# A change to a kernel

A Trainium2 kernel in raw Bass. Each change is traced through the code before it is run; then its result is given, and at the end why.

## The inputs

The reference program's inputs, by name, type and shape:

~~~text
x: float32 [4, 512, 256]
ctx_1024: float32 [4, 512, 256]
L0_attn_W_in: float32 [1024, 256]
L0_attn_conv_w: float32 [512, 4]
L0_attn_conv_b: float32 [512]
L0_attn_W_xproj: float32 [33, 512]
L0_attn_A_log: float32 [16]
L0_attn_D_param: float32 [512]
L0_attn_W_out: float32 [256, 512]
L0_xattn_ig_kernel: float32 [768, 4]
L0_xattn_ig_bias: float32 [4]
L0_xattn_fg_kernel: float32 [768, 4]
L0_xattn_fg_bias: float32 [4]
L0_xattn_outnorm_weight: float32 [4, 64]
L0_ffn_gate_w: float32 [256, 8]
L0_ffn_w1: float32 [8, 256, 1024]
L0_ffn_w2: float32 [8, 1024, 256]
L0_ffn_w3: float32 [8, 256, 1024]
~~~

## The kernel

This version passes the check below. Parts that the changes do not touch are left out, as marked.

~~~python
from contextlib import ExitStack
import concourse.bass as bass
from concourse import mybir
F32 = mybir.dt.float32
F32R = mybir.dt.float32r
BF16 = mybir.dt.bfloat16
I32 = mybir.dt.int32
ALU = mybir.AluOpType
ACT = mybir.ActivationFunctionType
AX_X = mybir.AxisListType.X
RMAX = bass.bass_isa.ReduceOp.max
P = 128
B, S, D = 4, 512, 256
T = B * S
NQ = S // P
NT = T // P
# ... lines 17 to 30 left out
REGION = T + P
ROW = D + 4
WCOLS = 2 * KD * F + (F // P) * D
SURE = 2 * T // P // 2
# ... lines 35 to 55 left out
def decoder_kernel(nc, x, xT, ctx, ctxT, w_inT, conv_w, conv_b, w_xT, a_log, d_param, w_outT, gate_k, gate_b,
                   outnorm, router_w, w_exp, out):
    slots = nc.dram_tensor("slots", [(E * REGION) + P, ROW], F32).ap()
    total = nc.dram_tensor("total", [T + P, D], F32).ap()
    yscan = nc.dram_tensor("scan_out", [P, B, NJ, S], F32).ap()
    coef = nc.dram_tensor("scan_coef", [S, 3 * B * NS], F32).ap()
    with ExitStack() as stack:
# ... lines 63 to 67 left out
        xcol = sb("xcol", KD * T)[:, :].rearrange("p (k t) -> p k t", k=KD)
        n1, n2, n3, n4 = KD * 2 * DI + 4 * 516 + 2 * S, NT * H * DV + KD * T, NJ * T, 3 * WCOLS
# ... lines 70 to 113 left out
        assert at[0] <= NT * H * DV + KD * T, at
        at = [0]
        vaug = carve(region2, at, (NT, H, DV))
        ctxc = carve(region2, at, (KD, T))
        at = [0]
        xc = carve(region3, at, (NJ, T))
# ... lines 120 to 126 left out
        tot_at = NJ * T - 2 * NQ * H * DV
# ... lines 128 to 130 left out
        zs = carve(region4, at, (NJ, T))
# ... lines 132 to 143 left out
        def wslot(off):
            return bigr[:, bass.ds(off, 2 * WCOLS)]
# ... lines 146 to 150 left out
        yout = carve(region1, at, (2, D))
# ... lines 152 to 157 left out
        assert at[0] <= NJ * T, at
# ... lines 159 to 242 left out
        assert at[0] <= KD * T
# ... lines 244 to 249 left out
        whole, leading, lead, lead128 = (sb(n, 1) for n in ("whole", "leading", "lead", "lead128"))
# ... lines 251 to 273 left out
        rid = sb("rid", 2, I32)
# ... lines 275 to 387 left out
        fb_dma, fb_step, fb_gate, fb_out = (sem(f"fallback_{n}") for n in ("dma", "step", "gate", "out"))
# ... lines 389 to 404 left out
        shift_done, fin_done, out_done = sem("shift_done"), sem("fin_done"), sem("out_done")
# ... lines 406 to 415 left out
        def bc(ap, axis, shape):
            return ap.unsqueeze(axis).to_broadcast(shape)
# ... lines 418 to 428 left out
        def _(sp):
# ... lines 430 to 454 left out
            sp.dma_start(total[T:T + P, :], padrow[:, 0:D]).then_inc(total_set, 16)
# ... lines 456 to 469 left out
            def residual(u):
                first, n = UNITS[u]
                sp.wait_ge(x2_done, u + 1)
                sp.dma_start(total[first * P:(first + n) * P, :].rearrange("(i p) d -> p i d", p=P),
                             xtok[:, first:first + n, 0:D]).then_inc(total_set, 16)
            sp.dma_start(wstage, w_exp[0]).then_inc(w_loaded, 16)
            for u in range(2):
                residual(u)
            sp.wait_ge(w_ready, 1)
            sp.dma_start(wstage, w_exp[1]).then_inc(w_loaded, 16)
            for u in range(2, len(UNITS)):
                residual(u)
            sp.wait_ge(scattered, 16 * 2 * EARLY)
            sp.dma_start(fxg, slots[0:P, :]).then_inc(first_loaded, 16)
            sp.wait_ge(scattered, 16 * 2 * LEAD)
            sp.dma_start(xg[:, 0], slots[P:2 * P, :]).then_inc(xg_loaded[0], 16)
            sp.wait_ge(tables_done, 1)
            npair = sp.value_load(tab_n[0:1, 0:1], min_val=SURE, max_val=NB // 2)
            slot = sp.value_load(tab_slot[0:1, 1:2], min_val=0, max_val=E * REGION)
            sp.wait_ge(last_scattered, 16 * 2 * (NT - LEAD))
            sp.dma_start(xg[:, 1], slots[bass.ds(slot, P), :]).then_inc(xg_loaded[1], 16)
            sp.wait_ge(events_done, 1)
            events = sp.value_load(tab_n[0:1, 2:3], min_val=2, max_val=E)
            def regroup(g, s):
                if not isinstance(g, int) or g >= 2:
                    sp.wait_ge(turned, 2 * g - 2)
                    sp.sem_inc(sp_gate, 1)
                sp.wait_ge(mid_done, 2 * g + 2)
                for c in range(NC):
                    sp.dma_start(hgrp[CH * c:CH * (c + 1), s].rearrange("p a q r -> p (a q r)"),
                                 hmid[:, s, c].rearrange("p q r -> p (q r)")).then_inc(grouped[s], 16)
            def expert_of(n):
                return sp.value_load(tab_ev[0:1, bass.ds(n, 1)], min_val=0, max_val=E - 1)
            def load_up(e, half):
                part = slice(half * UP_PART, (half + 1) * UP_PART)
                sp.dma_start(wstage[:, part], w_exp[bass.ds(e, 1)].squeeze(0)[:, part]).then_inc(w_up_loaded, 16)
            def load_down(e):
                sp.dma_start(wstage[:, ACT_PART:], w_exp[bass.ds(e, 1)].squeeze(0)[:, ACT_PART:]).then_inc(w_down_loaded, 16)
            def event_of(g):
                return sp.value_load(tab_event[0:1, bass.ds(g, 1)], min_val=1, max_val=E - 1)
            def load_ahead(g):
                begun = sp.value_load(tab_load[0:1, bass.ds(g, 1)], min_val=0, max_val=7)
                far = not isinstance(g, int) or g > 3
                with sp.If(begun > 0):
                    for n in range(2 if far else 1):
                        with sp.If((begun & (1 << n)) > 0):
                            event = event_of(g - (n + 1))
                            e = expert_of(event + 2)
                            sp.wait_ge(w_low_up, 2 * event + n)
                            load_up(e, n)
                    if far:
                        with sp.If((begun & 4) > 0):
                            event = event_of(g - 3)
                            e = expert_of(event + 2)
                            sp.wait_ge(w_ready, event + 2)
                            load_down(e)
            sp.wait_ge(y_sent[1], 16)
            regroup(0, 0)
            regroup(1, 1)
            with sp.If(events > 2):
                sp.wait_ge(w_ready, 2)
                e = expert_of(2)
                for half in range(2):
                    load_up(e, half)
            regroup(2, 0)
            with sp.If(events > 2):
                load_down(expert_of(2))
            load_ahead(2)
            def pair(p):
                regroup(2 * p - 1, 1)
                load_ahead(2 * p - 1)
                regroup(2 * p, 0)
                load_ahead(2 * p)
            all_pairs(sp, pair)
            for s in range(2):
                for landed, count in ((xg_loaded[s], 16 * npair + 16), (y_sent[s], 16 * npair + 16 * s)):
                    sp.wait_ge(landed, count)
                    sp.sem_inc(sp_gate, 1)
            def rows_of(t, u):
                first, n = ENDS[u]
                return t[first * P:(first + n) * P, :].rearrange("(i p) d -> p i d", p=P)
# ... lines 551 to 556 stand in the diff
        def scan_step_by_step(pool):
            n = [0]
            def link(ins):
                n[0] += 1
                ins.then_inc(fb_step, 1)
                pool.wait_ge(fb_step, n[0])
            dst = coef.rearrange("(q p) (w b n) -> w b p q n", p=P, w=3, b=B)
            for w, src in enumerate((abar[:, :, 0:NS], bbar, xdbl[:, :, NS:2 * NS])):
                for b in range(B):
                    pool.dma_start(dst[w, b], src.rearrange("p (q b) n -> p b q n", b=B)[:, b]).then_inc(fb_dma, 16)
            pool.wait_ge(fb_dma, 16 * 3 * B)
            for item in ("gcT", "lbT", "rbT", ("laT", 0), ("laT", 1), ("raT", 0), ("raT", 1)):
                wait_drained(pool, item)
            for q in range(NQ - 1):
                wait_filled(pool, ("S", q))
            for b in range(B):
                wait_filled(pool, ("M1", b))
                wait_filled(pool, ("M2", b))
            pool.wait_ge(hst_done, 1)
            link(pool.memset(fb_h, 0.0))
            per = 4
            base = n[0]
            ops = 9
            with pool.Fori(0, S // per) as it:
                pool.dma_start(fb_c, coef.rearrange("(c s) w -> c (s w)", s=per)[bass.ds(it, 1), :]
                               .squeeze(0).partition_broadcast(P)).then_inc(fb_dma, 16)
                pool.wait_ge(fb_dma, 16 * 3 * B + 16 * (it + 1))
                for s in range(per):
                    done = [it * (per * ops) + (base + s * ops)]
                    def step(ins):
                        done[0] = done[0] + 1
                        ins.then_inc(fb_step, 1)
                        pool.wait_ge(fb_step, done[0])
                    c = fb_c[:, s * 3 * B * NS:(s + 1) * 3 * B * NS].rearrange("p (w b n) -> p w b n", w=3, b=B)
                    full = [P, B, NJ, NS]
                    xs = xc.rearrange("p j (b t) -> p b j t", b=B)[:, :, :, bass.ds(it * per + s, 1)].to_broadcast(full)
                    step(pool.tensor_tensor(fb_h, fb_h, bc(c[:, 0], 2, full), ALU.mult))
                    step(pool.tensor_tensor(fb_t, xs, bc(c[:, 1], 2, full), ALU.mult))
                    step(pool.tensor_tensor(fb_h, fb_h, fb_t, ALU.add))
                    pool.sem_inc(fb_gate, 1)
                    step(pool.tensor_scalar(fb_h, fb_h, CLIP, -CLIP, ALU.min, ALU.max))
                    step(pool.tensor_tensor(fb_t, fb_h, bc(c[:, 2], 2, full), ALU.mult))
                    for w in (8, 4):
                        step(pool.tensor_tensor(fb_t[:, :, :, 0:w], fb_t[:, :, :, 0:w], fb_t[:, :, :, w:2 * w], ALU.add))
                    step(pool.tensor_tensor(fb_t[:, :, :, 0:2], fb_t[:, :, :, 0:2], fb_t[:, :, :, 2:4], ALU.add))
                    step(pool.tensor_tensor(fb_y[:, :, :, s:s + 1], fb_t[:, :, :, 0:1], fb_t[:, :, :, 1:2], ALU.add))
                pool.sem_inc(fb_gate, 1)
                pool.dma_start(yscan.rearrange("p b j t -> p (b j) t")[:, :, bass.ds(it * per, per)],
                               fb_y.rearrange("p b j t -> p (b j) t")).then_inc(fb_out, 16)
                pool.wait_ge(fb_out, 16 * (it + 1))
            pool.dma_start(yx[:, 0:B, :], yscan.rearrange("p b j t -> p b (j t)")).then_inc(fb_out, 16)
            pool.wait_ge(fb_out, 16 * (S // per + 1))
        @block.gpsimd
        def _(pool):
            count = [0]
            def link(ins):
                count[0] += 1
                ins.then_inc(pool_step, 1)
                pool.wait_ge(pool_step, count[0])
            def keep(ap, pattern, base, cm, op=ALU.is_ge, fill=0.0, out=None):
                link(pool.affine_select(out=out if out is not None else ap, in_=ap, pattern=pattern, compare_op=op,
                                        fill=fill, base=base, channel_multiplier=cm))
            link(pool.memset(ident[:, :], 0.0))
            keep(ident[:, :], [[-1, P]], 0, 1, ALU.not_equal, 1.0)
            link(pool.memset(wxT[:, :, NX:], 0.0))
            link(pool.tensor_tensor(twofold, ident[:, 0:NX], ident[:, P // 2:P // 2 + NX], ALU.add))
            link(pool.memset(ones[:, :], 1.0))
            keep(ones[:, :], [[1, P]], 0, -1, out=tri[:, :])
            keep(tri[:, :].rearrange("p (c t) -> p c t", t=CH), [[-CH, NC], [0, CH]], 0, 1,
                 out=tri32[:, :].rearrange("p (c t) -> p c t", t=CH))
            keep(ones[:, :], [[-1, P]], -1, 1, out=behind)
            keep(behind.rearrange("p (c t) -> p c t", t=CH), [[CH, NC], [0, CH]], CH - 1, -1,
                 out=rest[:, :].rearrange("p (c t) -> p c t", t=CH))
            for r in range(NC - 1):
                keep(tri[:, :], [[0, P]], -CH * (r + 1), 1, out=since[:, r * P:(r + 1) * P])
            keep(ones[:, 0:NC - 1], [[-CH, NC - 1]], 0, 1, out=mask_la[:, :])
            keep(mask_la[:, :], [[CH, NC - 1]], CH - 1, -1)
            keep(ones[:, 0:NC - 1], [[-CH, NC - 1]], -CH, 1, out=mask_ra[:, :])
            link(pool.memset(ones16[:, :], 1.0))
            keep(ones16[:, :], [[1, P]], 0, -1, ALU.is_gt, out=before16[:, :])
# ... lines 637 to 647 left out
            link(pool.iota(padrow[:, D:D + 1], [[0, 1]], base=T, channel_multiplier=1, allow_small_or_imprecise_dtypes=True))
# ... lines 649 to 695 left out
            def scatter(tiles, g):
# ... lines 697 to 701 left out
                for i in tiles:
                    for k in range(2):
                        pool.indirect_dma_start(
                            out=slots, out_offset=bass.IndirectOffsetOnAxis(ap=pos[:, k, i:i + 1], axis=0),
                            in_=xtok[:, i, :], in_offset=None).then_inc(scattered if i < LEAD else last_scattered, 16)
            def low_weights(first, n):
                for k in range(first, first + n):
                    part = slice(k * WPART, (k + 1) * WPART)
                    pool.tensor_tensor(lo_of(slot_at[0])[:, part], wstage[:, part], hi_of(slot_at[0]).bitcast(F32)[:, part],
                                       ALU.subtract).then_inc(w_lo, 1)
            pool.wait_ge(w_hi, 1)
            low_weights(0, WPARTS)
            pool.wait_ge(w_lo, WPARTS)
            pool.sem_inc(w_ready, 1)
            rsqrt(NQ * H)
            head_weights(0)
            rsqrt(NQ)
            rsqrt(NQ * H)
            head_weights(1)
            rsqrt(NQ)
            scatter(range(0, 2), 0)
            rsqrt(NQ * H)
            scatter(range(2, 3), 0)
            head_weights(2)
            scatter(range(3, 4), 0)
            rsqrt(NQ)
            scatter(range(NQ, NQ + 2), 1)
            late = UNITS[B - 1][1]
            rsqrt(late * H)
            rsqrt((NQ - late) * H, late * H)
            scatter(range(NQ + 2, 2 * NQ), 1)
            rsqrt(late)
            rsqrt(NQ - late, late)
            scatter(range(2 * NQ, 3 * NQ), 2)
            scatter(range(3 * NQ, NT), 3)
            pool.wait_ge(total_set, 16 * (1 + len(UNITS)))
            wait_drained(pool, "fy")
            pool.indirect_dma_start(out=total, out_offset=bass.IndirectOffsetOnAxis(ap=frid[:, 0:1], axis=0),
                                    in_=fyout, in_offset=None, compute_op=ALU.add).then_inc(y_sent[1], 16)
            pool.wait_ge(w_hi, 2)
            pool.wait_ge(events_done, 1)
            for n in range(LO_PARTS):
                part = slice(n * WCOLS // LO_PARTS, (n + 1) * WCOLS // LO_PARTS)
                pool.tensor_tensor(lo_of(slot_at[1])[:, part], wstage[:, part], hi_of(slot_at[1]).bitcast(F32)[:, part],
                                   ALU.subtract).then_inc(w_lo, 1)
            pool.wait_ge(w_lo, WPARTS + LO_PARTS)
            e = pool.value_load(tab_ev[0:1, 1:2], min_val=1, max_val=E - 1)
            with pool.If(e > 1):
                pool.dma_start(wstage, w_exp[bass.ds(e, 1)].squeeze(0)).then_inc(w_again, 16)
                pool.wait_ge(w_again, 16)
                pool.tensor_tensor(hi_of(slot_at[1]), wstage, bc(zero[:, 0], 1, [P, WCOLS]), ALU.add).then_inc(w_step, 1)
                pool.wait_ge(w_step, 1)
                pool.tensor_tensor(lo_of(slot_at[1]), wstage, hi_of(slot_at[1]).bitcast(F32), ALU.subtract).then_inc(w_step, 1)
                pool.wait_ge(w_step, 2)
            pool.sem_inc(w_low_up, 1)
            pool.sem_inc(w_ready, 1)
            def event_of(g):
                return pool.value_load(tab_event[0:1, bass.ds(g, 1)], min_val=1, max_val=E - 1)
            def next_off(g):
                return pool.value_load(tab_noff[0:1, bass.ds(g, 1)], min_val=0, max_val=max(slot_at))
            def low_up(g):
                event, off = event_of(g), next_off(g)
                pool.wait_ge(w_hi, event + 2)
                pool.sem_inc(pool_gate, 1)
                for half in range(2):
                    part = slice(half * UP_PART, (half + 1) * UP_PART)
                    pool.tensor_tensor(lo_of(off)[:, part], wstage[:, part], hi_of(off).bitcast(F32)[:, part],
                                       ALU.subtract).then_inc(w_low_up, 1)
            def split_down(g):
                event, off = event_of(g), next_off(g)
                pool.wait_ge(w_low_up, 2 * event + 1)
                pool.wait_ge(w_down_loaded, 16 * event)
                pool.wait_ge(down_done, 2 * g)
                pool.sem_inc(pool_gate, 1)
                pool.tensor_tensor(hi_of(off)[:, ACT_PART:], wstage[:, ACT_PART:], bc(zero[:, 0], 1, [P, WCOLS - ACT_PART]),
                                   ALU.add).then_inc(w_rest, 1)
                pool.wait_ge(w_rest, event)
                pool.sem_inc(pool_gate, 1)
                pool.tensor_tensor(lo_of(off)[:, ACT_PART:], wstage[:, ACT_PART:], hi_of(off).bitcast(F32)[:, ACT_PART:],
                                   ALU.subtract).then_inc(w_ready, 1)
            def send_block(g, s):
                pool.wait_ge(y_sent[1 - s], 8 * (g + s) if s else 8 * g + 16)
                pool.wait_ge(yout_done, g + 1)
# ... lines 785 to 790 stand in the diff
                for s in range(2):
                    g = 2 * p + s
                    if isinstance(g, int) and g == 0:
                        continue
                    if not isinstance(g, int) or g >= 2:
                        send_block(g - 2, s)
                        with pool.If(begins(g - 1)):
                            split_down(g - 1)
                    with pool.If(begins(g)):
                        low_up(g)
            pair(0)
            pair(1)
            all_pairs(pool, pair)
# ... lines 804 to 809 stand in the diff
        def _(act):
            def conv_in(n):
                j = n % NJ
                wait_filled(act, ("xp", n))
                if n == 0:
                    act.wait_ge(ld_taps, 16 * 2)
                if n >= CBUFS:
                    act.wait_ge(xc_done, n - CBUFS + 1)
                act.activation(cbuf[:, n % CBUFS], ps(("xp", n))[:, :], ACT.Identity, bias=convb[:, j:j + 1],
                               scale=convw[:, j, TAPS - 1:TAPS]).then_inc(tap_done, 1)
            def gate_in(n):
                b, j = divmod(n, NJ)
                wait_filled(act, ("z", n))
                drain(("z", n), act.activation(zs[:, j, b * S:(b + 1) * S], ps(("z", n))[:, :], ACT.Silu))
            def conv_out(n):
                b, j = divmod(n, NJ)
                act.wait_ge(conv_done, n + 1)
                act.activation(xc[:, j, b * S:(b + 1) * S], cbuf[:, n % CBUFS], ACT.Silu).then_inc(xc_done, 1)
            def input_sums(b):
                wait_filled(act, ("xdT", b))
                if b:
                    wait_filled(act, ("xd", b - 1))
                drain(("xdT", b), act.copy(xdT, ps(("xdT", b))[:, :]))
            def by_tokens(b):
                for q in range(NQ):
                    i = NQ * b + q
                    wait_filled(act, ("xt", i))
                    drain(("xt", i), act.copy(xct(b, q), ps(("xt", i))[:, :]))
            for n in range(B * NJ):
                if n % NJ == 2 and n > NJ:
                    input_sums(n // NJ - 1)
                    by_tokens(n // NJ - 1)
                conv_in(n)
                if n < GATES_LAST:
                    gate_in(n)
                if n:
                    conv_out(n - 1)
            for n in range(GATES_LAST, B * NJ):
                gate_in(n)
                if n == GATES_LAST + 1:
                    conv_out(B * NJ - 1)
            input_sums(B - 1)
            act.wait_ge(ld_small, 16 * 6)
            act.activation(aneg, alog[:, :], ACT.Exp).then_inc(exp_done, 1)
            act.wait_ge(vmin_done, 1)
            act.activation(expv, horner, ACT.Exp).then_inc(exp_done, 1)
            by_tokens(B - 1)
            act.wait_ge(dtA_done, 1)
            act.activation(abar[:, :, 0:NS], dtA[:, :, 0:NS], ACT.Exp).then_inc(exp_done, 1)
            def cum(item, h):
                return ps(item)[:, h * 256:(h + 1) * 256].rearrange("p (i n) -> p i n", n=NS)
            wait_filled(act, "cumB")
            act.activation(ediff[:, 0:2], ps("cumB")[:, :].rearrange("p (r i n) -> p r i n", r=2, n=NS),
                           ACT.Exp).then_inc(cumexp_done, 1)
            wait_filled(act, "cumC")
            act.activation(ediff[:, 2], cum("cumC", 0), ACT.Exp).then_inc(cumexp_done, 1)
            act.activation(wt[:, :, 0:NS], cum("cumC", 1), ACT.Exp).then_inc(cumexp_done, 1)
            wait_filled(act, "cumD")
            act.activation(la[:, :, 3 * NS:4 * NS], cum("cumD", 0), ACT.Exp).then_inc(cumexp_done, 1)
            drain("cumD", act.activation(dec, ps("cumD")[:, 256:256 + NQ], ACT.Exp))
            wait_filled(act, "cumA")
            act.activation(lb[:, :, 0:NS], cum("cumA", 0), ACT.Exp, scale=-1.0).then_inc(cumexp_done, 1)
            act.activation(rb[:, :, 0:NS], cum("cumA", 0), ACT.Exp).then_inc(cumexp_done, 1)
            act.activation(rc[:, :, 0:NS], cum("cumA", 1), ACT.Exp).then_inc(cumexp_done, 1)
            for item, dst in (("abT", hst[:, 0]), (("raT", 0), raT[:, 0]), (("raT", 1), raT[:, 1]), ("lbT", lbT), ("rbT", rbT),
                              ("gcT", gcT), (("laT", 0), laT[:, 0]), (("laT", 1), laT[:, 1])):
                wait_filled(act, item)
                src = ps(item)[:, :]
                drain(item, act.copy(dst, src if item == "abT" else src.rearrange("p (q t) -> p q t", t=P)))
            act.wait_ge(scan_checked, 1)
            clipped = act.value_load(bad[0:1, 0:1], min_val=0, max_val=1)
            with act.If(clipped < 1):
                for j in range(NJ):
                    for b in range(B):
                        wait_filled(act, ("y", b, j))
                        act.sem_inc(y_ready, 1)
            with act.If(clipped > 0):
                for j in range(NJ):
                    for b in range(B):
                        wait_filled(act, ("y", b, j))
# ... lines 890 to 999 left out
            def slot_of(g):
                return act.value_load(tab_slot[0:1, bass.ds(g, 1)], min_val=0, max_val=E * REGION)
            def load_rows(g, s):
# ... lines 1003 to 1006 left out
                act.dma_start(xg[:, s], slots[bass.ds(slot, P), :]).then_inc(xg_loaded[s], 16)
# ... lines 1008 to 1010 left out
            def high_turned(g, u):
                act.wait_ge(turned, 2 * g + (u + 1))
                if not isinstance(g, int) or g:
                    act.wait_ge(down_done, 2 * g + (u - 1))
                act.copy(hTh[:, u], bank[4 + u][:, :].rearrange("p (c t) -> p c t", t=P)).then_inc(hTh_done, 1)
            def high_up(g):
                with act.If(act.value_load(tab_first[0:1, bass.ds(g, 1)], min_val=0, max_val=1) > 0):
                    event = act.value_load(tab_event[0:1, bass.ds(g, 1)], min_val=1, max_val=E - 1)
                    off = act.value_load(tab_noff[0:1, bass.ds(g, 1)], min_val=0, max_val=max(slot_at))
# ... lines 1020 to 1023 left out
            def pair(p):
                for s in range(2):
                    g = 2 * p + s
                    silu(g, 0)
                    if isinstance(g, int) and g == 0:
# ... lines 1029 to 1059 left out
        def _(dve):
# ... lines 1061 to 1143 left out
                    ins = dve.tensor_copy(hst[:, 0], ps(("S", 0))[:, :])
                else:
                    ins = dve.scalar_tensor_tensor(hst[:, q], hst[:, q - 1], dec[:, q:q + 1], ps(("S", q))[:, :],
                                                   ALU.mult, ALU.add)
# ... lines 1148 to 1172 left out
            def ask(var, add, at=0):
                asked[0] += 1
                n = var.shape[1]
                if isinstance(add, float):
# ... lines 1177 to 1263 left out
            rend = ps("R")[:, :].rearrange("p (q b n) -> p q b n", q=NQ, b=B)
# ... lines 1265 to 1489 left out
            def row_meta(g, s):
# ... lines 1491 to 1498 left out
                chain(dve.tensor_scalar(first, xg[:, s, D + 1:D + 2], eblk[:, bass.ds(g, 1)], None, ALU.is_equal))
                if isinstance(g, int) and g == 0:
# ... lines 1501 to 1573 left out
            def keep_meta(g, s):
                dve.wait_ge(meta_done, g + 1)
                if not isinstance(g, int) or g >= 2:
# ... lines 1577 to 1585 left out
            def turn(g, s, u):
                if u == 0:
                    dve.wait_ge(grouped[s], 32 * (g - s) + 64)
                if not isinstance(g, int) or g:
# ... lines 1590 to 1596 left out
            def weigh(g, s, down_in=6):
                dve.wait_ge(meta_kept, g + 1)
                if not isinstance(g, int) or g >= 2:
                    dve.wait_ge(y_sent[s], 8 * (g - s) + 16 * s)
                dve.tensor_copy(rid[:, s:s + 1], kept[:, s, 0:1]).then_inc(rid_done, 1)
                dve.wait_ge(rid_done, g + 1)
                dve.wait_ge(down_done, 2 * g + 2)
                dve.tensor_scalar(yout[:, s], bank[down_in][:, 0:D], kept[:, s, 1:2], None, ALU.mult).then_inc(yout_done, 1)
            def pair(p):
                for s in range(2):
                    g = 2 * p + s
                    if isinstance(g, int) and g == 0:
# ... lines 1609 to 1622 left out
                    if not isinstance(g, int) or g >= 2:
# ... lines 1624 to 1644 left out
        def _(pe):
# ... lines 1646 to 1703 left out
            def total(item, h, left, last=False):
# ... lines 1705 to 1710 left out
            total("cumB", 0, since[:, 0:P])
            total("cumB", 1, since[:, P:2 * P], True)
            claim("cumC")
            total("cumC", 0, since[:, 2 * P:3 * P])
            total("cumC", 1, behind, True)
            claim("cumD")
            total("cumD", 0, rest[:, :])
# ... lines 1718 to 1723 left out
            total("cumA", 0, tri32[:, :])
            total("cumA", 1, tri[:, :], True)
# ... lines 1726 to 2008 left out
            def turn_rows(g, s):
                pe.wait_ge(xg_loaded[s], 8 * (g - s) + 16)
                if isinstance(g, int) and g == 0:
# ... lines 2012 to 2049 left out
            def up(g, s, u, off):
                pe.wait_ge(xgT_done, g + 1)
                if not isinstance(g, int) or g:
# ... lines 2053 to 2060 left out
            def down(g, u, off, high, low, into=6):
                pe.wait_ge(hTh_done, 2 * g + (u + 1))
                pe.wait_ge(hTl_done, 2 * g + (u + 1))
                if into == 6 and u == 0 and (not isinstance(g, int) or g):
# ... lines 2065 to 2076 left out
            def event_of(g):
                return pe.value_load(tab_event[0:1, bass.ds(g, 1)]) & (E - 1)
            def offset_of(event):
                return ((event & 1) * (slot_at[1] - slot_at[0]) + slot_at[0]).with_bounds(min_val=0, max_val=max(slot_at))
            def pair(p):
                for s in range(2):
                    g = 2 * p + s
                    if isinstance(g, int) and g == 0:
# ... lines 2085 to 2096 left out
                    if isinstance(g, int) and g == 1:
# ... lines 2098 to 2115 left out
def kernel(**inputs):
# ... lines 2117 to 2120 left out
    x, ctx = (a[k].reshape(T, D) for k in ("x", "ctx_1024"))
    w1, w3 = (a[k].reshape(E, KD, P, F).transpose(0, 2, 1, 3).reshape(E, P, KD * F) for k in ("L0_ffn_w1", "L0_ffn_w3"))
    w2 = a["L0_ffn_w2"].reshape(E, F // P, P, D).transpose(0, 2, 1, 3).reshape(E, P, (F // P) * D)
    laid = {
        "x": x, "xT": x.T, "ctx": ctx, "ctxT": ctx.T,
        "w_inT": a["L0_attn_W_in"].T, "conv_w": a["L0_attn_conv_w"], "conv_b": a["L0_attn_conv_b"].reshape(NJ, P).T,
        "w_xT": a["L0_attn_W_xproj"].T, "a_log": a["L0_attn_A_log"], "d_param": a["L0_attn_D_param"].reshape(NJ, P).T,
        "w_outT": a["L0_attn_W_out"].T,
        "gate_k": np.concatenate([a["L0_xattn_ig_kernel"], a["L0_xattn_fg_kernel"]], axis=1),
        "gate_b": np.concatenate([a["L0_xattn_ig_bias"], a["L0_xattn_fg_bias"]]),
        "outnorm": a["L0_xattn_outnorm_weight"].reshape(D), "router_w": a["L0_ffn_gate_w"],
        "w_exp": np.concatenate([w1, w3, w2], axis=2),
# ... lines 2133 to 2139 left out
    args.append(nc.dram_tensor("out", (T, D), F32, kind="ExternalOutput").ap())
# ... lines 2141 to 2143 left out
~~~

## The check

Each version is built for the chip and then run in the instruction-level simulator with its race detector on. The run must end, and the outputs must be finite and agree with the reference within bounds. A version can fail by a data race, a semaphore race, a deadlock, NaN or inf, wrong values, a read of memory that it has not written, or a refusal by the build. The simulator fills memory that was never written with NaN and refuses most reads of bytes that still belong to an earlier tile.

## Change 1, to the kernel above

~~~diff
--- before.py
+++ after.py
@@ -551,6 +551,7 @@
             for u, (first, n) in enumerate(ENDS):
                 sp.dma_start(ya[:, first:first + n, :], rows_of(total, u)).then_inc(y_back[u], 16)
             for u, (first, n) in enumerate(ENDS):
+                sp.wait_ge(fb_out, 16)
                 sp.wait_ge(fin_done, u + 1)
                 sp.dma_start(rows_of(out, u), ya[:, first:first + n, :]).then_inc(out_done, 16)
             sp.wait_ge(out_done, 16 * len(ENDS))
@@ -785,6 +786,7 @@
                 pool.sem_inc(pool_gate, 1)
                 pool.indirect_dma_start(out=total, out_offset=bass.IndirectOffsetOnAxis(ap=rid[:, s:s + 1], axis=0),
                                         in_=yout[:, s], in_offset=None, compute_op=ALU.add).then_inc(y_sent[s], 16)
+                if not isinstance(g, int) and False: pass
             def begins(g):
                 return pool.value_load(tab_first[0:1, bass.ds(g, 1)], min_val=0, max_val=1) > 0
             def pair(p):
@@ -804,6 +806,10 @@
             last = pool.value_load(tab_n[0:1, 1:2], min_val=2 * SURE - 2, max_val=NB - 2) + 1
             send_block(last - 1, 0)
             send_block(last, 1)
+            pool.indirect_dma_start(out=out, out_offset=bass.IndirectOffsetOnAxis(ap=rid[:, 0:1], axis=0),
+                                    in_=yout[:, 0], in_offset=None, bounds_check=T - 1, oob_is_err=False).then_inc(fb_out, 16)
+            pool.indirect_dma_start(out=yout[:, 0], out_offset=None, in_=total,
+                                    in_offset=bass.IndirectOffsetOnAxis(ap=rid[:, 0:1], axis=0)).then_inc(fb_dma, 16)
             for first, n in ENDS:
                 rsqrt(n, first)
         @block.scalar
~~~

### Trace

1. Hunks in order.
 - SP final loop: adds `sp.wait_ge(fb_out, 16)` before each `fin_done` wait, ahead of the stores from `ya` to `out`.
 - `send_block`: adds `if not isinstance(g, int) and False: pass`, which emits nothing.
 - Pool tail: adds an indirect scatter of `yout[:, 0]` into `out` by `rid[:, 0:1]`, with `fb_out` +16. It then adds an indirect gather from `total` into `yout[:, 0]` by the same `rid`, with `fb_dma` +16. Both follow `send_block(last, 1)`.

2. Can the SP wait hang? SP reaches it after the `y_sent` waits and the `y_back` loads. Pool issues the scatter straight after `send_block(last, 1)`, before the final `rsqrt` calls. That send needs `yout_done` at `last + 1`, which VectorE gives from `weigh`. Nothing in that chain needs `fin_done` or an SP store. The scatter adds 16, so the wait is met; there is no cycle.

3. Are scatter operands ready? With npair = 8, for example, the last blocks are 14 (slot 0) and 15 (slot 1). `send_block(14, 0)` waits `yout_done >= 15`. In `weigh`, `rid[:, s:s+1]` is written with `rid_done`, which is waited for before `yout` is written. So `rid[:, 0]` and `yout[:, 0]` hold block 14, and VectorE has no later slot 0 block. The reads follow their writers.

4. Are indices in range? `padrow` column D is an iota with base T, so padding rows name T to T+127. `out` has T rows, and `bounds_check=T - 1, oob_is_err=False` is asked to drop those rows. `total` has T+P rows, so the gather stays inside it. Shapes are [P, D] on both sides of each copy.

5. Does the scatter spoil `out`? SP stores to `out` wait for `fb_out >= 16`. The Trainium skill's page on DMA says that the full 16 means all data has landed. With the fallback not taken, those 16 come only from the scatter, so the stores come after it and rewrite every row. Values in `out` are then the intended ones.

6. What if the fallback ran? `scan_step_by_step` raises `fb_out` to 16 * 129, and then SP's wait passes on old increments, leaving the scatter unordered with the stores. The line that calls the fallback lies outside the print, so this is a possible second fault only where the fallback runs.

7. Is `yout[:, 0]` safe between the two new DMAs? The scatter reads `yout[:, 0]` as its source. The next Pool instruction starts a gather whose destination is the same `yout[:, 0]`, 256 fp32 per partition. Between them there is no `pool.wait_ge(fb_out, 16)`; the only wait on that increment is on SP. Both go through the Pool queue, but queue position gives only issue order. The same skill material says nothing orders DMAs across the 16 engines, and that the completion semaphore is the ordering an author has. The gather can overwrite rows that the scatter has not read yet. This is an unordered write against a read in SBUF.

8. Is the gather ordered with the accumulates into `total`? For block 14, `send_block(15, 1)` waits `y_sent[0] >= 8 * 16 = 128`. Slot 0 blocks 0, 2, ..., 14 are eight sends, 8 * 16 = 128, so block 14's accumulate has landed. Block 15's accumulate increments `y_sent[1]`, and Pool never waits for it before the gather. The gather reads token rows of block 14, and a token routed to both experts, or pad rows, may appear in block 15 too. So `total` is also read while an accumulate may be writing it. The passing code puts a `y_sent[1 - s]` wait before every accumulate; the gather has none.

9. Does anything else meet the gather? `fb_dma` is not waited for in the tail. `yout` is in `region1`; its neighbours are in omitted lines, so nothing rests on them. The three SP reads of `total` are reads beside a read. SP's `y_sent` waits come before `y_back` as before, so the final sum is intact.

10. Weighing. The final values would likely be right, since `out` is rewritten and the gathered tile has no printed reader. The `yout[:, 0]` conflict does not depend on indices or routing and occurs on every run. The `total` conflict comes beside it. The semaphore reuse needs the fallback. The run is forecast to stop with a data race at the gather after the scatter.

Verdict before the run: it fails with a data race (chance of passing: 6 in 100).

### Result

The version passed the check.

## Why change 1 passed

A near version failed with a data race:

~~~text
RaceCondition: Single-core race (core 0)
WRITE(out) without proper synchronization with prior op WRITE(out) that updates fallback_out to 16, but this WRITE only waited on fallback_out >= 0. Both are SDMA packets (numbered per (queue, engine) ring, over the whole run, in the order their producers registered them): prior is packet #69 on SWDGE queue 0 (qPoolDynamic) engine 0; current is packets on HWDGE queue of SP (qSPDynamicHW) engines 0,1,2,3,4,5,6,7,8,9,10,11,12,13,14,15 (#209 on engine 0): different DMA queues, and nothing but a waited semaphore orders packets across queues. Remedy: wait the earlier DMA's semaphore before issuing  [cut]
[cut]
~~~

From that version to this one:

~~~diff
--- before.py
+++ after.py
@@ -552,4 +552,5 @@
                 sp.dma_start(ya[:, first:first + n, :], rows_of(total, u)).then_inc(y_back[u], 16)
             for u, (first, n) in enumerate(ENDS):
+                sp.wait_ge(fb_out, 16)
                 sp.wait_ge(fin_done, u + 1)
                 sp.dma_start(rows_of(out, u), ya[:, first:first + n, :]).then_inc(out_done, 16)
@@ -809,5 +810,5 @@
                                     in_=yout[:, 0], in_offset=None, bounds_check=T - 1, oob_is_err=False).then_inc(fb_out, 16)
             pool.indirect_dma_start(out=yout[:, 0], out_offset=None, in_=total,
-                                    in_offset=bass.IndirectOffsetOnAxis(ap=rid[:, 0:1], axis=0)).then_inc(fb_out, 16)
+                                    in_offset=bass.IndirectOffsetOnAxis(ap=rid[:, 0:1], axis=0)).then_inc(fb_dma, 16)
             for first, n in ENDS:
                 rsqrt(n, first)
~~~

The easiest break is the write-write pair on `out`: Pool's scatter puts raw `yout[:, 0]` rows there, and SP's HWDGE stores from `ya` write the same tensor. `sp.wait_ge(fb_out, 16)` now stands before each store. The near version lacked it, and its message names this pair: the store "only waited on fallback_out >= 0" against the write that "updates fallback_out to 16". The rule, that only a waited semaphore orders packets across queues, comes from the message.

The second edit keeps 16 meaningful. With both tail DMAs on `fb_out` the total would be 32, and their increments together could reach 16 before the scatter had landed. The Trainium skill's DMA page warns of that. With the gather on `fb_dma`, 16 means the scatter alone. The "to 16" also shows that the fallback, whose last count is 16 * 129, had not raised `fb_out`.

The wait cannot hang, since Pool issues the scatter before the last `rsqrt` calls. The stores then rewrite the scattered rows.

The scatter's read and the gather's write of `yout[:, 0]` share one SWDGE queue and the same 128 partitions. The checker accepted them, likely by order within each ring. The skill's page says that when a later descriptor of one engine's queue completes, an earlier one has finished reading.

The trace in hindsight. Step 7 went wrong. From "nothing orders DMAs across the 16 engines" it called the scatter's read against the gather's write of `yout[:, 0]` certain. It assumed without checking that one row falls to different engines, and passed over the same page's guarantee that the earlier descriptor has finished reading. Both DMAs are Pool's, with the same 128-row tile, so each row likely stays on one ring.

Step 8's concern is a read after an accumulate: the last block's write to `total`, then the gather with no wait on `y_sent[1]`. Its remark that every accumulate has a `y_sent[1 - s]` wait before it is too wide: that holds in `send_block`, while the first accumulate, by `frid`, waits for `total_set`. The passing version has that accumulate and the gather with no wait between them, and the checker reported nothing, so likely the last two blocks named no row in common in this run. By the skill's page the gather may read stale rows on the chip where the two blocks share a row (not run). No printed line reads the gathered tile, and SP waits for `y_sent` before `y_back`, so the output would not show it.

Step 6's stale-count fault also stands in this version when the fallback runs (not run). Step 9's "three SP reads" has no basis, because the length of `ENDS` is not printed. The example in steps 3 and 8 cannot occur: `SURE` is 2 * 2048 // 128 // 2 = 16, so `npair` is at least 16 and the last blocks are at least 30 and 31, not 14 and 15. With npair = 16 the wait on `y_sent[0]` is for 8 * 32 = 256, which is sixteen sends, so the ordering argued there is unchanged. Apart from that example steps 2 to 5 hold, and step 5 had the deciding line.

To carry over. When a DMA write is added beside another queue's write of the same tensor, check that the later writer is issued only after a count that cannot be reached before the first DMA has landed. For two DMAs on one queue, where each shared row falls to the same engine in both, separate a later write over an earlier read from a later read of an earlier write, since the skill's page guarantees only that the earlier read has finished.
